# A change to a kernel

A Trainium2 kernel in raw Bass. Each change is traced through the code before it is run; then its result is given, and at the end why.

## The inputs

From the reference program:

~~~python
kernel_name = 'mk_gnn_resnorm_d2_gnn_r8_28f723'
~~~

The reference program's inputs, by name, type and shape:

~~~text
x: float32 [6250, 128]
src: int32 [100000]
dst: int32 [100000]
edge_weight: float32 [100000]
L0_gnn_W1: float32 [128, 128]
L0_gnn_b1: float32 [128]
L0_gnn_W2: float32 [256, 128]
L0_gnn_b2: float32 [128]
L0_gnn_W3: float32 [128, 128]
L0_gnn_b3: float32 [128]
L1_gnn_W: float32 [128, 128]
L1_gnn_b: float32 [128]
~~~

## The kernel

This version passes the check below. Parts that the changes do not touch are left out, as marked.

~~~python
import concourse.bass as bass
from concourse import mybir
from contextlib import ExitStack
P = 128
D = 128
N = 6250
E = 100000
H = -(-N // P)
NP = P * H
HX = -(-H // 4) * 4
GT = 4
GE = GT * P
TA = 2 * GT
PA = 98
T = PA * TA
EP = T * P
G = T // GT
# ... lines 18 to 25 stand in the diff
LASTE = E - (PA - 1) * EPA
CH = 7
CN = CH * P
NORM = [8, 8, 8, 8, 8, 6, 3]
NC = len(NORM)
XL = 16
NBK = H
SL = 3
CK = 2
FR = P
K = T // CK
GK = GT // CK
# ... lines 38 to 40 left out
NF = K
NPAIR = NF + NBK - 1
PU = 20
PL = 10
# ... lines 45 to 55 stand in the diff
THIRD = 1.0 / 3.0
NB = -(-H // GT)
LO = 64
# ... lines 59 to 66 stand in the diff
F32 = mybir.dt.float32
I32 = mybir.dt.int32
U8 = mybir.dt.uint8
BF = mybir.dt.bfloat16
def gnn_kernel(nc, x, src, dst, edge_weight, W1, b1, W2, b2, W3, b3, WL, bL, out):
    ds = bass.ds
    IOA = bass.IndirectOffsetOnAxis
    with ExitStack() as ctx:
        def sb(name, shape, dt=F32):
            return ctx.enter_context(nc.sbuf_tensor(name, shape, dt))
        def psum(name, shape):
            return ctx.enter_context(nc.psum_tensor(name, shape, F32))
        def sem(name):
            return ctx.enter_context(nc.semaphore(name))
        def dram(name, shape, dt=F32):
            return nc.dram_tensor(name, shape, dt, kind="Internal").ap()
        q_tab = dram("q_tab", [NP, D])
        seg_tab = dram("seg_tab", [EP, D])
        p_tab = dram("p_tab", [HX * P, D])
# ... lines 86 to 88 left out
        seg_row_tab = dram("seg_row_tab", [G, 2, GE], U8)
# ... lines 90 to 92 left out
        after = sb("after", [P, P])
# ... lines 94 to 98 left out
        iota_p = sb("iota_p", [P, 1])
        iota_f = sb("iota_f", [P, P])
        node_id = sb("node_id", [P, H])
        diff = sb("diff", [P, P])
# ... lines 103 to 111 stand in the diff
        is_last = sb("is_last", [P, 1])
# ... lines 113 to 130 left out
        qg = whole[:, 3 * HX * D:3 * HX * D + RING * GE].rearrange("p (r t d) -> p r t d", t=GT, d=D)
# ... lines 132 to 146 left out
        blk_t = sb("blk_t", [P, T])
        src_ti = sb("src_ti", [P, T], I32)
        late = sb("late", [P, 2, T])
        w_t, slot_t = late[:, 0, :], late[:, 1, :]
# ... lines 151 to 167 left out
        part = sb("part", [P, max(NORM), 6])
        mv = sb("mv", [P, H, 2])
        std = sb("std", [P, H])
# ... lines 171 to 185 stand in the diff
        begin = sb("begin", [NBK, 1])
# ... lines 187 to 193 left out
        slot_cols = slot_vals[:, :, :].rearrange("p k v -> p (k v)")
        run = sb("run", [P, 2, GE])
        run_e = sb("run_e", [P, UN, GT, D])
        l1 = lambda at, n: whole[:, at:at + n]
        loaded = l1(2 * GT * 132, PL * RW).rearrange("p (r w) -> p r w", w=RW)
        pick = l1(HX * D, 2 * CK * GK * SLOTS).rearrange("p (s j e) -> p s j e", s=2, j=CK)
        fat = l1(HX * D + 2 * GT * SLOTS, RR * RW).rearrange("p (r w) -> p r w", w=RW)
        node_hot = l1(HX * D, PS * SL * P).rearrange("p (r q n) -> p r q n", q=SL, n=P)
        later = junk[0:WIDE, :, :].rearrange("p t d -> p (t d)").bitcast(BF)[:, 0:2 * GK * FR].rearrange("p (s c j) -> p s c j", s=2, c=GK)
# ... lines 203 to 215 stand in the diff
        rel_rows = m1[:, :, :].rearrange("p a e -> p (a e)").bitcast(U8)
# ... lines 217 to 224 left out
        hot = [c for a in (win[:, :, :, :].rearrange("p a t d -> p (a t d)"), oh[:, :, :].rearrange("p a e -> p (a e)"),
# ... lines 226 to 228 left out
        m1_ps = psum("m1_ps", [P, 2, GE])
        z_ps = psum("z_ps", [P, 2, GE])
        t_ps = psum("t_ps", [P, 2, GE])
        s_ps = psum("s_ps", [P, 2, GE])
# ... lines 233 to 239 left out
        COUNT, MANY = GT * NBK, GT * NBK + GK * NBK
        firsts_bank, step_bank = s_ps[0:WIDE, 0, 0:K], s_ps[0:WIDE, 0, 0:K]
        begin_bank, passed_bank = s_ps[0:NBK, 1, 0:1], t_ps[:, 0, 0:NPAIR]
        fat_bank = [z_ps, t_ps]
# ... lines 244 to 250 stand in the diff
        pads_set = sem("pads_set")
        dst_ld, src_ld, w_ld, wt_ld = map(sem, ("dst_ld", "src_ld", "w_ld", "wt_ld"))
        x_ld = [sem(f"x_ld{k}") for k in range(-(-H // XL))]
        consts_a, consts = sem("consts_a"), sem("consts")
        dve_own, counted = sem("dve_own"), sem("counted")
# ... lines 256 to 259 left out
        src_ready, tr_out, tr_copied = sem("src_ready"), sem("tr_out"), sem("tr_copied")
# ... lines 261 to 264 left out
        tile_rows = [sem(f"tile_rows{k}") for k in range(len(edge_rows))]
# ... lines 266 to 276 stand in the diff
        turn_done, passed_ps, pairs_done, blocks_done = map(sem, ("turn_done", "passed_ps", "pairs_done", "blocks_done"))
        fat_zero = sem("fat_zero")
        q_ld = [sem(f"q_ld{s}") for s in range(RING)]
        oh_done, m1_done, relu1, z_done, relu2, run_done, t_done, run_ev = map(
            sem, ("oh_done", "m1_done", "relu1", "z_done", "relu2", "run_done", "t_done", "run_ev"))
# ... lines 282 to 286 left out
        rel_ready, perm_step, perm_ready, vals_ps, vals_in = map(sem, ("rel_ready", "perm_step", "perm_ready", "vals_ps", "vals_in"))
# ... lines 288 to 291 left out
        fat_st = [sem(f"fat_st{s}") for s in range(RR)]
# ... lines 293 to 295 left out
        def grp(i, r, n=UN):
# ... lines 297 to 311 stand in the diff
        node = lambda a: a.rearrange("(h p) d -> p h d", p=P)
        block = ctx.enter_context(nc.Block())
        @block.gpsimd
        def _(pool):
            nc.gpsimd.memset(ident[:], 0.0).then_inc(consts_a, 1)
            nc.gpsimd.memset(shift[:], 0.0).then_inc(consts_a, 1)
# ... lines 318 to 324 stand in the diff
            nc.gpsimd.iota(lasts[:, TA:TA + 1], pattern=[[0, 1]], base=0, channel_multiplier=TA, **kw).then_inc(consts, 1)
# ... lines 326 to 338 stand in the diff
                                    pattern=[[1, P]], channel_multiplier=-1).then_inc(consts, 1)
            nc.gpsimd.affine_select(out=shift[:], in_=shift[:], compare_op=ALU.not_equal, fill=1.0, base=-1,
                                    pattern=[[-1, P]], channel_multiplier=1).then_inc(consts, 1)
            nc.gpsimd.affine_select(out=corner[:], in_=corner[:], compare_op=ALU.not_equal, fill=1.0, base=1 - P,
                                    pattern=[[1, P]], channel_multiplier=P).then_inc(consts, 1)
            pool.wait_ge(consts, CONSTS - 1)
            nc.gpsimd.affine_select(out=diff[:], in_=ident[:], compare_op=ALU.not_equal, fill=-1.0, base=-1,
                                    pattern=[[1, P]], channel_multiplier=-1).then_inc(consts, 1)
# ... lines 347 to 350 left out
            for c in range(CH):
                k = c % len(edge_rows)
                pool.wait_ge(tile_found, c + 1)
                if c >= len(edge_rows):
                    pool.wait_ge(counted, c - len(edge_rows) + 1)
                for h in range(CH):
# ... lines 357 to 372 stand in the diff
            pool.wait_ge(fat_zero, 1)
            for k in range(K):
# ... lines 375 to 378 left out
                pool.indirect_dma_start(tab[:, :], IOA(ap=row_at[0:FR, k:k + 1], axis=0), fat[0:FR, k % RR, :], None).then_inc(fat_st[k % RR], 16)
        @block.sync
        def _(sp):
# ... lines 382 to 398 left out
            for a, sbuf in ((seg_row_tab[:, 0, :], rel_u8), (seg_row_tab[:, 1, :], cont_u8)):
                sp.dma_start(a.rearrange("(p q) e -> p q e", p=PA),
                             sbuf[:, :].rearrange("p (q e) -> p q e", e=GE)).then_inc(tabs_st, 16)
            sp.wait_ge(base_ld, 16)
            sp.dma_start(base_row[:, :], base_tab[:, :]).then_inc(base_ld, 16)
            for k in range(HX // GT):
                sp.wait_ge(pq_sb, 2 * k + 2)
# ... lines 406 to 414 stand in the diff
            bases = {}
            def windows(table, g):
                if g % 2 == 0:
                    _, bases[0] = nc.values_load_multi_w_load_instructions(
                        base_row[0:1, GT * g:GT * (g + 2)], engines=bass.OrderedEngineSet([mybir.EngineType.SP]), min_val=0, max_val=NP,
# ... lines 420 to 444 stand in the diff
                         rel_rows[:, 0:full_rows * P].rearrange("p (j e) -> p j e", e=P)).then_inc(rel_st, 16)
            sp.dma_start(rel_tab[full_rows * P:SL * K, :], rel_rows[0:SL * K - full_rows * P, full_rows * P:(full_rows + 1) * P]).then_inc(rel_st, 16)
# ... lines 447 to 486 left out
        def _(act):
# ... lines 488 to 547 left out
            def run_copy(i, r):
                act.wait_ge(t_done, grp(i, r) + 1)
                if old(i, r - UN):
                    act.wait_ge(run_st[r % UN], 16 * i_of(i, r))
                nc.scalar.activation(run_e[:, r % UN, :, :], t_ps[:, r % 2, :].rearrange("p (t d) -> p t d", d=D), ACT.Copy).then_inc(run_ev, 1)
            def store(i, r):
# ... lines 554 to 573 stand in the diff
                nc.scalar.activation(std[:, cols], mv[:, cols, 1], ACT.Sqrt, bias=eps[:]).then_inc(std_done, 1)
# ... lines 575 to 632 left out
        def _(dve):
# ... lines 634 to 640 left out
            V.memset(dst_i[96:PA, LASTE:], N).then_inc(pads_set, 1)
            V.memset(src_i[96:PA, LASTE:], N).then_inc(pads_set, 1)
            V.memset(w_a[96:PA, LASTE:], 0.0).then_inc(pads_set, 1)
# ... lines 644 to 650 stand in the diff
# ... lines 651 to 655 left out
            dve.wait_ge(consts, CONSTS)
# ... lines 657 to 738 left out
            places(0, 0, SPLIT * CH, (SPLIT + 1) * CH)
            one_hots(range(SPLIT * CH))
            for c in range(SPLIT + 1, CH):
# ... lines 742 to 779 stand in the diff
                    dve.wait_ge(p_ps, HX // GT)
                    link(V.tensor_scalar(src_hi[:], src_ti[:, 0:T], 8, None, ALU.logical_shift_right))
                    V.tensor_scalar(vals[:, :, 0], rel_t[:], float(RELS), None, ALU.mult)
                if part == 1:
                    V.tensor_scalar(vals[:, :, 1], src_hi[:], 256.0, None, ALU.mult)
                    link(V.scalar_tensor_tensor(vals[:, :, 2], src_hi[:], -256.0, src_ti[:, 0:T], ALU.mult, ALU.add))
                if part == 2:
                    link(V.tensor_copy(w_hi, w_t[:]))
                    link(V.tensor_tensor(w_rest[:], w_t[:], w_hi, ALU.subtract))
# ... lines 789 to 828 stand in the diff
                if old(i, r - 2, RING):
                    dve.wait_ge(t_done, grp(i, r - 2, RING) + 1)
                first = 0.0
# ... lines 832 to 863 stand in the diff
# ... lines 864 to 866 left out
# ... lines 867 to 881 stand in the diff
                link(last)
                for h in range(NORM[c]):
                    last = V.bn_aggr(mv[:, norm_cols[c].start + h, :], part[:, h, :])
                last.then_inc(var_done, 1)
            def scales(n, c):
# ... lines 887 to 889 left out
# ... lines 890 to 896 stand in the diff
# ... lines 897 to 901 left out
            V.tensor_tensor_scan(total[:], lots[:], lots[:], 0.0, ALU.add, ALU.max).then_inc(sums_done, 1)
# ... lines 903 to 907 left out
            V.tensor_scalar(moved[:], moved[:], begin[:, :], None, ALU.add).then_inc(moved_done, 1)
            link(V.tensor_scalar(last_f[:], total[:, K - 1:K], begin[:, :], -1.0, ALU.add, ALU.add))
            link(V.tensor_scalar(last_i[:], last_f[:], 0.0, None, ALU.max))
            link(V.tensor_scalar(last_i[:], last_i[:], 7, None, ALU.logical_shift_right))
# ... lines 912 to 918 stand in the diff
            dve.wait_ge(rel_split, 1)
            V.scalar_tensor_tensor(slot_vals[:, :, 0], rel_f[:], -float(RELS), slot_vals[:, :, 0], ALU.mult, ALU.add).then_inc(rel_split, 1)
# ... lines 921 to 1032 left out
        def _(pe):
# ... lines 1034 to 1118 left out
            for b in range(HX // GT):
                if b >= len(place_ps):
                    pe.wait_ge(p_ev, b - len(place_ps) + 1)
                for j in range(GT):
# ... lines 1123 to 1179 stand in the diff
            pe.wait_ge(tr_copied, 3)
            def second(i, r):
                s = r % 2
                pe.wait_ge(relu1, grp(i, r, RING) + 1)
                if old(i, r - 2, RING):
                    pe.wait_ge(run_done, grp(i, r - 2, RING) + 1)
                mm(z_ps[:, s, :], lhsT=w3[:], rhs=m1[:, s, :], start=True, stop=True).then_inc(z_done, 1)
            def by_edge(i, r):
                s = r % 2
                pe.wait_ge(run_done, grp(i, r, RING) + 1)
                if old(i, r - 2, RING):
                    pe.wait_ge(run_ev, grp(i, r - 2, RING) + 1)
                for j in range(GT):
# ... lines 1193 to 1209 stand in the diff
            mm(begin_bank, lhsT=after[0:NBK, 0:NBK], rhs=total[:, K - 1:K], start=True, stop=True).then_inc(begin_ps, 1)
            pe.wait_ge(moved_done, 1)
            mm(step_bank, lhsT=diff_w[:], rhs=moved[:], start=True, stop=True).then_inc(step_ps, 1)
            pe.wait_ge(turn_done, 1)
            pe.wait_ge(run_ev, G)
            mm(passed_bank, lhsT=ones[0:NBK, :], rhs=passed[:], start=True, stop=True).then_inc(passed_ps, 1)
# ... lines 1216 to 1295 left out
~~~

## The check

Each version is built for the chip and then run in the instruction-level simulator with its race detector on. The run must end, and the outputs must be finite and agree with the reference within bounds. A version can fail by a data race, a semaphore race, a deadlock, NaN or inf, wrong values, a read of memory that it has not written, or a refusal by the build. The simulator fills memory that was never written with NaN and refuses most reads of bytes that still belong to an earlier tile. The race detector takes semaphore waits and drains, with what follows from them, as order. Queue order serves between TensorE's matmuls and transposes, except in the row-tile case below; on another engine it does not order a compute instruction's write after an earlier compute instruction's read, whatever the distance. It also counts as data races, when nothing orders them, two engines on one PSUM bank and 32-partition quadrant, reads included; two matmuls from different row tiles of one tiling mode into one bank and quadrant; and two Pool instructions in which different Q7 cores both read or both write the same 16 partitions, the cores being counted from each operand's start partition. A wait on an engine's compute instruction covers its earlier compute instructions. Most reads of SBUF or PSUM bytes last written under another tensor's name are refused, padding included.

## Change 1, to the kernel above

~~~diff
--- before.py
+++ after.py
@@ -18,8 +18,8 @@
 UN = 4
 IT = G // UN
 RING = 3 * UN
-RB = 6
-LATE = 2
+RB = 3 * UN
+AHEAD = 3
 ITR = G // RING
 EPA = TA * P
 LASTN = N - (H - 1) * P
@@ -45,11 +45,9 @@
 PS = 5
 AHEAD = 4
 RR = 8
-SLOT_STEPS = 3
-SB = 4
-ST = SB * GT
+SLOT_STEPS = 5
+ST = 2 * GT
 NV = 6
-PERM_LAG = 6
 PERM_STEPS = 4
 RELS = 8192
 ROUND = 12582912.0
@@ -59,8 +57,8 @@
 WIDE = LO + NBK
 SPLIT = 4
 EPS = 1e-5
-WEIGHTS, CONSTS = 6, 14
-assert sum(NORM) == H and SPLIT * CH % GT == 0 and H == CH * CH and G % UN == 0 and NPAIR % PU == 0 and CK * P + (SL - 1) * NBK <= SL * FR and RR % (2 * GK) == 0 and G % SB == 0 and RING % SB == 0 and N < RELS and 0 < LASTE <= EPA and 0 < LASTN <= P
+WEIGHTS, CONSTS = 6, 13
+assert sum(NORM) == H and SPLIT * CH % GT == 0 and H == CH * CH and G % UN == 0 and NPAIR % PU == 0 and CK * P + (SL - 1) * NBK <= SL * FR and RR % (2 * GK) == 0 and G % 2 == 0 and RING % UN == 0 and UN % 2 == 0 and N < RELS and 0 < LASTE <= EPA and 0 < LASTN <= P
 ALU = mybir.AluOpType
 ACT = mybir.ActivationFunctionType
 AX_X = mybir.AxisListType.X
@@ -103,9 +101,7 @@
         scratch = sb("scratch", [P, NPAIR])
         after_b = sb("after_b", [P, P], BF)
         ones_b = sb("ones_b", [P, P], BF)
-        three_b = sb("three_b", [P, P], BF)
-        unit_b = sb("unit_b", [P, GK * NBK], BF)
-        keep = sb("keep", [P, GK, NBK + 1])
+        keep = sb("keep", [P, 2 * GK, NBK + 1])
         after_w = sb("after_w", [NBK, WIDE])
         diff_w = sb("diff_w", [NBK, WIDE])
         step_b = sb("step_b", [WIDE, K], BF)
@@ -171,15 +167,15 @@
         rstd = sb("rstd", [P, H])
         shift_by = sb("shift_by", [P, H])
         eps = sb("eps", [P, 1])
-        row_bc = sb("row_bc", [P, RB, 2 * GE], U8)
+        row_bc = sb("row_bc", [P, UN, 2 * GE], U8)
         win = sb("win", [P, UN, GT, D])
         oh = sb("oh", [P, 2, GE])
         junk = sb("junk", [P, GT, P])
-        blk_oh = sb("blk_oh", [P, 2, GT, NBK], BF)
-        third = sb("third", [P, GK * NBK])
-        rows3 = sb("rows3", [P, GK, NBK + 1])
-        first_b = sb("first_b", [P, 2, GK, NBK + 1], BF)
-        _, picked = (scratch[:, k * GT * NBK:(k + 1) * GT * NBK].rearrange("p (t b) -> p t b", b=NBK) for k in range(2))
+        blk_oh = sb("blk_oh", [P, 4, GT, NBK], BF)
+        third = sb("third", [P, 2, GK * NBK])
+        rows3 = sb("rows3", [P, 2 * GK, NBK + 1])
+        first = sb("first", [P, 2 * GK, NBK + 1])
+        picked = scratch[:, 0:2 * GT * NBK].rearrange("p (t b) -> p t b", b=NBK)
         many = whole[0:NBK, 4 * HX * D:4 * HX * D + K]
         firsts, step_hi = (whole[0:WIDE, 4 * HX * D + k * K:4 * HX * D + (k + 1) * K] for k in (1, 2))
         lots, total, moved, passed = (whole[0:NBK, 3 * HX * D + k * NPAIR:3 * HX * D + k * NPAIR + (K, K, K, NPAIR)[k]] for k in range(4))
@@ -203,13 +199,15 @@
         row_at = sb("row_at", [P, K], I32)
         free0 = 2 * HX * D
         vals = l1(free0, T * NV // 2).bitcast(BF).rearrange("p (t v) -> p t v", v=NV)
-        row_hot = l1(free0 + T * NV // 2, ST * P // 2).bitcast(BF).rearrange("p (t r) -> p t r", r=P)
-        slot_hot = l1(free0 + T * NV // 2 + ST * P // 2, ST * SL * NV // 2).bitcast(BF).rearrange("p (t q v) -> p t q v", q=SL, v=NV)
-        free1 = free0 + T * NV // 2 + ST * P // 2 + ST * SL * NV // 2
+        row_hot = l1(free0 + T * NV // 2, ST * P).bitcast(BF).rearrange("p (s t r) -> p s t r", s=2, r=P)
+        slot_hot = l1(free0 + T * NV // 2 + ST * P, ST * SL * NV).bitcast(BF).rearrange("p (s t q v) -> p s t q v", s=2, q=SL, v=NV)
+        free1 = free0 + T * NV // 2 + ST * P + ST * SL * NV
         src_hi = l1(free1, T).bitcast(I32)
         w_rest = l1(free1 + T, T)
         slot_third, slot_row, slot_q = (l1(free1 + 2 * T + k * ST, ST) for k in range(3))
         q_hot = l1(free1 + 2 * T + 3 * ST, ST * SL).rearrange("p (t q) -> p t q", q=SL)
+        edge_oh = l1(HX * D, 4 * GE).rearrange("p (r e) -> p r e", e=GE)
+        edge_row = l1(HX * D + 4 * GE, RB * GE // 2).bitcast(U8).rearrange("p (r e) -> p r e", e=2 * GE)
         after_l1 = 3 * HX * D + 4 * NPAIR
         comb_i, rel_i = (l1(after_l1 + k * SL * K, SL * K).bitcast(I32) for k in range(2))
         rel_f = l1(after_l1 + 2 * SL * K, SL * K)
@@ -244,7 +242,7 @@
         sum_bank = [a[:, k, 0:D] for a in (m1_ps, z_ps, t_ps) for k in range(2)][:PS]
         VALS = MANY + GK
         VG = GK * SL * NV
-        vals_of = lambda s: s_ps[:, s, VALS:VALS + SB // 2 * VG]
+        vals_bank = s_ps[:, :, VALS:VALS + VG]
         rel_banks = [z_ps[:, 0, :], z_ps[:, 1, :], m1_ps[:, 0, :]]
         lasts_v = lambda c: s_ps[:, c % 2, 0:CH * (TA + 1)].rearrange("p (h k) -> p h k", k=TA + 1)
         end_ps, in_col_ps, col_full_ps = s_ps[:, 1, 0:H], s_ps[:, 0, 0:H], s_ps[:, 0, H:2 * H]
@@ -266,11 +264,10 @@
         start_done, start_next = sem("start_done"), sem("start_next")
         full_done, full_sum = sem("full_done"), sem("full_sum")
         places_done, hot_done, placed_ps, placed = map(sem, ("places_done", "hot_done", "placed_ps", "placed"))
-        row_ld = [sem(f"row_ld{s}") for s in range(RB)]
+        row_ld = [sem(f"row_ld{s}") for s in range(RB // 2)]
         win_ld = [sem(f"win_ld{s}") for s in range(UN)]
         p_ps, p_ev, p_st = map(sem, ("p_ps", "p_ev", "p_st"))
         blk_done, slot_ps, slot_step, slot_done, many_ev = map(sem, ("blk_done", "slot_ps", "slot_step", "slot_done", "many_ev"))
-        first_done, occ_ps = sem("first_done"), sem("occ_ps")
         xw_st = sem("xw_st")
         lots_done, firsts_ps, sums_done, begin_ps, moved_done, step_ps, step_done = map(
             sem, ("lots_done", "firsts_ps", "sums_done", "begin_ps", "moved_done", "step_ps", "step_done"))
@@ -297,15 +294,15 @@
             return n * i + r
         def i_of(i, r, n=UN):
             return n // UN * i + r // UN
+        def pair(i, w, n=RING):
+            return n // 2 * i + w
         def runs(i, r, n=UN):
             return not isinstance(i, int) or 0 <= n * i + r < G
         def old(i, r, n=UN):
             return not isinstance(i, int) or n * i + r >= 0
-        def turn_of(i, r):
-            return RING // SB * i + r // SB
-        ROWS0 = [len(range(r, G, RB)) for r in range(RB)]
+        ROWS0 = [len(range(r, G // 2, RB // 2)) for r in range(RB // 2)]
         WINS0 = [len(range(r, G, UN)) for r in range(UN)]
-        PAIRS0 = [16 * (ROWS0[r] + (IT if r < UN else 0)) for r in range(RB)] + [16 * GT * (WINS0[r] + IT) for r in range(UN)]
+        PAIRS0 = [16 * (ROWS0[r] + (IT if r < UN else 0)) for r in range(RB // 2)] + [16 * GT * (WINS0[r] + IT) for r in range(UN)]
         def batch(b):
             return range(b * GT, min(H, (b + 1) * GT))
         tiles = tab.rearrange("(f p) w -> f p w", p=P)
@@ -318,7 +315,6 @@
             nc.gpsimd.memset(corner[:], 0.0).then_inc(consts_a, 1)
             nc.gpsimd.memset(ones[:], 1.0).then_inc(consts_a, 1)
             nc.gpsimd.memset(eps[:], EPS).then_inc(consts_a, 1)
-            nc.gpsimd.memset(three_b[:], 0.0).then_inc(consts_a, 1)
             kw = dict(allow_small_or_imprecise_dtypes=True)
             nc.gpsimd.iota(chunk_at[:], pattern=[[CN, CH]], base=0, channel_multiplier=0, **kw).then_inc(consts, 1)
             nc.gpsimd.iota(iota_n[:], pattern=[[1, CN]], base=0, channel_multiplier=0, **kw).then_inc(consts, 1)
@@ -326,13 +322,11 @@
             nc.gpsimd.iota(node_id[:], pattern=[[P, H]], base=0, channel_multiplier=1, **kw).then_inc(consts, 1)
             nc.gpsimd.iota(iota_p[:], pattern=[[0, 1]], base=0, channel_multiplier=1, **kw).then_inc(consts, 1)
             nc.gpsimd.iota(iota_f[:], pattern=[[1, P]], base=0, channel_multiplier=0, **kw).then_inc(consts, 1)
-            pool.wait_ge(consts_a, 6)
+            pool.wait_ge(consts_a, 5)
             nc.gpsimd.affine_select(out=ident[:], in_=ident[:], compare_op=ALU.not_equal, fill=1.0, base=0,
                                     pattern=[[-1, P]], channel_multiplier=1).then_inc(consts, 1)
             nc.gpsimd.affine_select(out=is_last[:], in_=ones[:, 0:1], compare_op=ALU.is_ge, fill=0.0, base=1 - NBK,
                                     pattern=[[0, 1]], channel_multiplier=1).then_inc(consts, 1)
-            nc.gpsimd.affine_select(out=three_b[:], in_=three_b[:], compare_op=ALU.not_equal, fill=float(SL), base=0,
-                                    pattern=[[-1, P]], channel_multiplier=1).then_inc(consts, 1)
             nc.gpsimd.affine_select(out=after_b[:], in_=ones[:], compare_op=ALU.is_gt, fill=0.0, base=0,
                                     pattern=[[1, P]], channel_multiplier=-1).then_inc(consts, 1)
             nc.gpsimd.affine_select(out=after[:], in_=ones[:], compare_op=ALU.is_gt, fill=0.0, base=0,
@@ -357,16 +351,17 @@
                     pool.indirect_dma_start(edge_rows[k][:, h, :], None, dst_tab[:, :],
                                             IOA(ap=tile_i[:, c * CH + h:c * CH + h + 1], axis=0)).then_inc(tile_rows[k], 16)
             pool.wait_ge(q_st, 16 * (HX // GT))
-            pool.wait_ge(tr_copied, 1)
-            for g in range(G):
-                if g >= RING:
-                    pool.wait_ge(m1_done, g - RING + 1)
-                for j in range(GT):
-                    t = GT * g + j
-                    pool.indirect_dma_start(qg[:, g % RING, j, :], None, q_tab[:, :], IOA(ap=src_ti[:, t:t + 1], axis=0)).then_inc(q_ld[g % RING], 16)
+            pool.wait_ge(p_ev, HX // GT)
+            for u in range(G // 2):
+                if u >= AHEAD:
+                    pool.wait_ge(m1_done, 2 * (u - AHEAD) + 2)
+                for g in (2 * u, 2 * u + 1):
+                    for j in range(GT):
+                        t = GT * g + j
+                        pool.indirect_dma_start(qg[:, g % RING, j, :], None, q_tab[:, :], IOA(ap=src_ti[:, t:t + 1], axis=0)).then_inc(q_ld[g % RING], 16)
             for s in range(UN):
                 pool.wait_ge(run_st[s], 16 * IT)
-            pool.wait_ge(vals_ps, G)
+            pool.wait_ge(vals_ps, G // 2)
             for h in range(H):
                 pool.indirect_dma_start(rows[:, h, :], None, seg_tab[:, :],
                                         IOA(ap=end_i[:, h:h + 1], axis=0)).then_inc(seg_ld[chunk_of[h]], 16)
@@ -406,9 +401,10 @@
                 b = min(H, (k + 1) * GT)
                 sp.dma_start(node(q_tab[k * GT * P:b * P, :]), q_sb[:, k * GT:b, :]).then_inc(q_st, 16)
             sp.wait_ge(tabs_st, 32)
-            def rows0(g):
-                sp.dma_start(row_bc[:, g % RB, :], seg_row_tab.rearrange("g a e -> g (a e)")[g:g + 1, :]
-                             .to_broadcast([P, 2 * GE])).then_inc(row_ld[g % RB], 16)
+            def rows0(u):
+                a = 2 * u % RB
+                sp.dma_start(edge_row[:, a:a + 2, :].rearrange("p s e -> p (s e)"), seg_row_tab.rearrange("(u s) a e -> u (s a e)", s=2)[u:u + 1, :]
+                             .to_broadcast([P, 4 * GE])).then_inc(row_ld[u % (RB // 2)], 16)
             def rows1(g):
                 sp.dma_start(row_bc[:, g % UN, 0:GK * SLOTS], rel_tab.rearrange("(g k) e -> g (k e)", k=GK * SL)[g:g + 1, :]
                              .to_broadcast([P, GK * SLOTS])).then_inc(row_ld[g % UN], 16)
@@ -420,25 +416,26 @@
                         skip_runtime_bounds_check_because="a count of segments opened before a tile is below the count of nodes")
                 for j in range(GT):
                     sp.dma_start(win[:, g % UN, j, :], table[ds(bases[0][GT * (g % 2) + j], P), :]).then_inc(win_ld[g % UN], 16)
-            sp.wait_ge(counted, CH)
-            for r in range(RB):
-                rows0(r)
             for b in range(HX // GT):
                 sp.wait_ge(p_ev, b + 1)
                 sp.dma_start(p_tab.rearrange("(h p) d -> p h d", p=P)[:, b * GT:(b + 1) * GT, :], p_sb[:, b * GT:(b + 1) * GT, :]).then_inc(p_st, 16)
             sp.wait_ge(p_st, 16 * (HX // GT))
             sp.wait_ge(base_ld, 32)
-            for r in range(UN):
-                windows(p_tab, r)
-            for g in range(G + LATE):
-                if g + UN < G:
-                    sp.wait_ge(m1_done, g + 1)
+            rows0(0)
+            for g in range(UN):
+                windows(p_tab, g)
+            for u in range(1, RB // 2):
+                rows0(u)
+            for v in range(G // 2 + 2):
+                if 2 * v + UN < G:
+                    sp.wait_ge(m1_done, 2 * v + 2)
                     sp.sem_inc(sp_waited, 1)
-                    windows(p_tab, g + UN)
-                if LATE <= g and g - LATE + RB < G:
-                    sp.wait_ge(run_done, g - LATE + 1)
+                    for g in (2 * v + UN, 2 * v + UN + 1):
+                        windows(p_tab, g)
+                if v >= 2 and 2 * (v - 2) + RB < G:
+                    sp.wait_ge(run_done, 2 * (v - 2) + 2)
                     sp.sem_inc(sp_waited, 1)
-                    rows0(g - LATE + RB)
+                    rows0(v - 2 + RB // 2)
             sp.wait_ge(rel_rows_done, len(rel_banks))
             full_rows = SL * K // P
             sp.dma_start(rel_tab[0:full_rows * P, :].rearrange("(j p) e -> p j e", p=P),
@@ -554,20 +551,29 @@
                 act.wait_ge(run_ev, grp(i, r) + 1)
                 act.dma_start(seg_tab.rearrange("(g t e) d -> g e t d", e=P, t=GT)[ds(grp(i, r), 1)].rearrange("a e t d -> (a e) t d"),
                               run_e[:, r % UN, :, :]).then_inc(run_st[r % UN], 16)
-            def many_copy(i, r):
-                act.wait_ge(slot_done, grp(i, r) + 1)
-                nc.scalar.activation(many[:, ds(GK * grp(i, r), GK)], s_ps[0:NBK, r % 2, MANY:MANY + GK], ACT.Copy).then_inc(many_ev, 1)
-            def step0(i, r):
-                for part, lag in ((relu_1, 2), (relu_2, 3), (run_copy, 4), (many_copy, 2), (store, 4)):
-                    if runs(i, r - lag):
-                        part(i, r - lag)
-            for r in range(UN):
-                step0(0, r)
-            with act.Fori(1, IT) as i:
-                for r in range(UN):
-                    step0(i, r)
-            for r in range(4):
-                step0(IT, r)
+            def many_copy(i, w):
+                act.wait_ge(slot_ps, pair(i, w, UN) + 1)
+                nc.scalar.activation(many[:, ds(2 * GK * pair(i, w, UN), 2 * GK)].rearrange("p (s c) -> p s c", s=2),
+                                     s_ps[0:NBK, :, MANY:MANY + GK], ACT.Copy).then_inc(many_ev, 1)
+            def step0(i, w):
+                for h in range(2):
+                    for part, lag in ((relu_1, 1), (relu_2, 2)):
+                        if runs(i, 2 * (w - lag)):
+                            part(i, 2 * (w - lag) + h)
+                if runs(i, 2 * (w - 1)):
+                    many_copy(i, w - 1)
+                for h in range(2):
+                    if runs(i, 2 * (w - 3)):
+                        run_copy(i, 2 * (w - 3) + h)
+                        store(i, 2 * (w - 3) + h)
+            for i in range(2):
+                for w in range(UN // 2):
+                    step0(i, w)
+            with act.Fori(2, IT) as i:
+                for w in range(UN // 2):
+                    step0(i, w)
+            for w in range(3):
+                step0(IT, w)
             def roots(n, c):
                 act.wait_ge(var_done, n * NC + c + 1)
                 cols = norm_cols[c]
@@ -644,7 +650,6 @@
             V.memset(x_sb[:, H - 1:HX, :], 0.0).then_inc(pads_set, 1)
             V.memset(col_off_i[:, H:], 0)
             V.memset(ones_b[:], 1.0)
-            V.memset(unit_b[:], 1.0 / P)
             V.memset(keep[:, :, 1:], 1.0)
             V.memset(keep[:, :, 0:1], 0.0)
             V.memset(rows3[:, :, 0:1], 0.0)
@@ -742,38 +747,39 @@
                 count(c)
             places(1, SPLIT * CH, H, H)
             one_hots(range(SPLIT * CH, H))
-            def one_hot(i, r):
-                s = r % 2
-                dve.wait_ge(row_ld[r % RB], 16 * (RING // RB * i + r // RB + 1))
-                if old(i, r - 2, RING):
-                    dve.wait_ge(m1_done, grp(i, r - 2, RING) + 1)
-                V.tensor_scalar(oh[:, s, :], row_bc[:, r % RB, 0:GE], iota_p[:], None, ALU.is_equal).then_inc(oh_done, 1)
-            def block_hot(i, r):
-                s = r % 2
-                if old(i, r - 2, RING):
-                    dve.wait_ge(slot_ps, grp(i, r - 2, RING) + 1)
-                V.tensor_tensor(blk_oh[:, s, :, :], iota_f[:, 0:NBK].unsqueeze(1).to_broadcast([P, GT, NBK]),
-                                blk_t[:, ds(GT * grp(i, r, RING), GT)].unsqueeze(2).to_broadcast([P, GT, NBK]), ALU.is_equal).then_inc(blk_done, 1)
-            def rows_of(i, r):
-                s = r % 2
-                dve.wait_ge(slot_ps, grp(i, r, RING) + 1)
-                V.tensor_scalar(third[:], s_ps[:, s, COUNT:COUNT + GK * NBK], THIRD, ROUND, ALU.mult, ALU.add).then_inc(slot_step, 1)
-            def firsts_of(i, r):
-                step = SLOT_STEPS * grp(i, r, RING)
+            def one_hot(i, w):
+                dve.wait_ge(row_ld[w % (RB // 2)], 16 * (i + w // (RB // 2) + 1))
+                if old(i, 2 * w - UN, RING):
+                    dve.wait_ge(m1_done, 2 * pair(i, w - 2) + 2)
+                a, b = 2 * w % 4, 2 * w % RB
+                V.tensor_scalar(edge_oh[:, a:a + 2, :], edge_row[:, b:b + 2, 0:GE], iota_p[:], None, ALU.is_equal).then_inc(oh_done, 1)
+            def block_hot(i, w):
+                a = 2 * w % 4
+                if old(i, 2 * w - UN, RING):
+                    dve.wait_ge(slot_ps, pair(i, w - 2) + 1)
+                V.tensor_tensor(blk_oh[:, a:a + 2, :, :].rearrange("p s t b -> p (s t) b"), iota_f[:, 0:NBK].unsqueeze(1).to_broadcast([P, 2 * GT, NBK]),
+                                blk_t[:, ds(2 * GT * pair(i, w), 2 * GT)].unsqueeze(2).to_broadcast([P, 2 * GT, NBK]), ALU.is_equal).then_inc(blk_done, 1)
+            def slots_of(i, w):
+                step = SLOT_STEPS * pair(i, w)
+                a = 2 * w % 4
+                dve.wait_ge(slot_ps, pair(i, w) + 1)
+                V.tensor_scalar(third[:, :, :], s_ps[:, :, COUNT:COUNT + GK * NBK], 1.0, THIRD, ALU.add, ALU.mult).then_inc(slot_step, 1)
                 dve.wait_ge(slot_step, step + 1)
-                V.tensor_scalar(rows3[:, :, 1:], third[:, :].rearrange("p (c b) -> p c b", b=NBK), ROUND, None, ALU.subtract
+                V.tensor_scalar(rows3[:, :, 1:], third[:, :, :].rearrange("p s (c b) -> p (s c) b", b=NBK), ROUND, ROUND, ALU.add, ALU.subtract
                                 ).then_inc(slot_step, 1)
                 dve.wait_ge(slot_step, step + 2)
-                if old(i, r - 2, RING):
-                    dve.wait_ge(occ_ps, grp(i, r - 2, RING) + 1)
-                V.tensor_tensor_scan(first_b[:, r % 2, :, :].rearrange("p c b -> p (c b)"), keep[:, :, :].rearrange("p c b -> p (c b)"),
-                                     rows3[:, :, :].rearrange("p c b -> p (c b)"), 0.0, ALU.mult, ALU.add).then_inc(first_done, 1)
-            def slots_of(i, r):
-                s = r % 2
-                dve.wait_ge(occ_ps, grp(i, r, RING) + 1)
-                V.tensor_tensor(picked[:, :, :], s_ps[:, s, 0:GT * NBK].rearrange("p (t b) -> p t b", b=NBK), blk_oh[:, s, :, :], ALU.mult).then_inc(slot_step, 1)
-                dve.wait_ge(slot_step, SLOT_STEPS * grp(i, r, RING) + SLOT_STEPS)
-                V.tensor_reduce(slot_t[:, ds(GT * grp(i, r, RING), GT)], picked[:, :, :], axis=AX_X, op=ALU.add).then_inc(slot_done, 1)
+                V.tensor_tensor_scan(first[:, :, :].rearrange("p c b -> p (c b)"), keep[:, :, :].rearrange("p c b -> p (c b)"),
+                                     rows3[:, :, :].rearrange("p c b -> p (c b)"), 0.0, ALU.mult, ALU.add).then_inc(slot_step, 1)
+                dve.wait_ge(slot_step, step + 3)
+                for s in range(2):
+                    last = V.scalar_tensor_tensor(picked[:, GT * s:GT * (s + 1), :].rearrange("p (c t) b -> p c t b", t=CK),
+                                                  first[:, GK * s:GK * (s + 1), 0:NBK].unsqueeze(2).to_broadcast([P, GK, CK, NBK]), float(SL),
+                                                  s_ps[:, s, 0:GT * NBK].rearrange("p (c t b) -> p c t b", t=CK, b=NBK), ALU.mult, ALU.add)
+                last.then_inc(slot_step, 1)
+                dve.wait_ge(slot_step, step + 4)
+                V.tensor_tensor(picked[:, :, :], picked[:, :, :], blk_oh[:, a:a + 2, :, :].rearrange("p s t b -> p (s t) b"), ALU.mult).then_inc(slot_step, 1)
+                dve.wait_ge(slot_step, step + 5)
+                V.tensor_reduce(slot_t[:, ds(2 * GT * pair(i, w), 2 * GT)], picked[:, :, :], axis=AX_X, op=ALU.add).then_inc(slot_done, 1)
             def values_split(part):
                 w_hi, w_mid = vals[:, :, 3], vals[:, :, 4]
                 if part == 0:
@@ -789,40 +795,31 @@
                 if part == 3:
                     link(V.tensor_copy(w_mid, w_rest[:]))
                     link(V.tensor_tensor(vals[:, :, 5], w_rest[:], w_mid, ALU.subtract))
-            def batch_of_slots(i, r):
-                return slot_t[:, ds(ST * turn_of(i, r), ST)]
-            def slot_thirds(i, r):
-                dve.wait_ge(slot_done, grp(i, r, RING) + SB)
-                V.tensor_scalar(slot_third[:], batch_of_slots(i, r), -1.0, THIRD, ALU.add, ALU.mult).then_inc(perm_step, 1)
-            def slot_rows(i, r):
-                dve.wait_ge(perm_step, PERM_STEPS * turn_of(i, r) + 1)
+            def slots_placed(i, w):
+                step = PERM_STEPS * pair(i, w)
+                s = w % 2
+                at = slot_t[:, ds(ST * pair(i, w), ST)]
+                dve.wait_ge(slot_done, pair(i, w) + 1)
+                V.tensor_scalar(slot_third[:], at, -1.0, THIRD, ALU.add, ALU.mult).then_inc(perm_step, 1)
+                dve.wait_ge(perm_step, step + 1)
                 V.tensor_scalar(slot_row[:], slot_third[:], ROUND, ROUND, ALU.add, ALU.subtract).then_inc(perm_step, 1)
-            def slot_columns(i, r):
-                dve.wait_ge(perm_step, PERM_STEPS * turn_of(i, r) + 2)
-                V.scalar_tensor_tensor(slot_q[:], slot_row[:], -float(SL), batch_of_slots(i, r), ALU.mult, ALU.add).then_inc(perm_step, 1)
-            def slot_hots(i, r):
-                dve.wait_ge(perm_step, PERM_STEPS * turn_of(i, r) + 3)
+                dve.wait_ge(perm_step, step + 2)
+                V.scalar_tensor_tensor(slot_q[:], slot_row[:], -float(SL), at, ALU.mult, ALU.add).then_inc(perm_step, 1)
+                if old(i, 2 * (w - 2), RING):
+                    dve.wait_ge(vals_ps, pair(i, w - 2) + 1)
+                V.tensor_tensor(row_hot[:, s, :, :], iota_f[:, :].unsqueeze(1).to_broadcast([P, ST, P]),
+                                slot_row[:, :].unsqueeze(2).to_broadcast([P, ST, P]), ALU.is_equal)
+                dve.wait_ge(perm_step, step + 3)
                 V.tensor_tensor(q_hot[:, :, :], iota_f[:, 0:SL].unsqueeze(1).to_broadcast([P, ST, SL]),
                                 slot_q[:, :].unsqueeze(2).to_broadcast([P, ST, SL]), ALU.is_equal).then_inc(perm_step, 1)
-            def slot_values(i, r):
-                dve.wait_ge(perm_step, PERM_STEPS * turn_of(i, r) + 4)
-                if old(i, r - SB, RING):
-                    dve.wait_ge(vals_ps, SB * turn_of(i, r))
-                V.tensor_tensor(slot_hot[:, :, :, :], vals[:, ds(ST * turn_of(i, r), ST), :].unsqueeze(2).to_broadcast([P, ST, SL, NV]),
-                                q_hot[:, :, :].unsqueeze(3).to_broadcast([P, ST, SL, NV]), ALU.mult)
-            def group_rows(i, r):
-                k = r % SB
-                if old(i, r - SB, RING):
-                    dve.wait_ge(vals_ps, grp(i, r - SB, RING) + 1)
-                V.tensor_tensor(row_hot[:, GT * k:GT * (k + 1), :], iota_f[:, :].unsqueeze(1).to_broadcast([P, GT, P]),
-                                slot_row[:, GT * k:GT * (k + 1)].unsqueeze(2).to_broadcast([P, GT, P]), ALU.is_equal).then_inc(perm_ready, 1)
-            def values_sum(i, r, s):
-                dve.wait_ge(vals_ps, grp(i, r, RING) + SB - 1 + s)
-                of_turn = slot_cols[:, ds(2 * SL * GK * SB * turn_of(i, r), 2 * SL * GK * SB)]
-                V.tensor_reduce(of_turn.rearrange("p (m s c) -> p m s c", s=2, c=2 * SL * GK)[:, :, s, :],
-                                vals_of(s).rearrange("p (m c v) -> p m c v", m=SB // 2, v=NV // 2), axis=AX_X, op=ALU.add).then_inc(vals_in, 1)
-            def turns(i, r):
-                return r % SB == 0 and runs(i, r, RING)
+                dve.wait_ge(perm_step, step + 4)
+                V.tensor_tensor(slot_hot[:, s, :, :, :], vals[:, ds(ST * pair(i, w), ST), :].unsqueeze(2).to_broadcast([P, ST, SL, NV]),
+                                q_hot[:, :, :].unsqueeze(3).to_broadcast([P, ST, SL, NV]), ALU.mult).then_inc(perm_ready, 1)
+            def values_sum(i, w):
+                dve.wait_ge(vals_ps, pair(i, w) + 1)
+                n = 2 * SL * GK
+                V.tensor_reduce(slot_cols[:, ds(2 * n * pair(i, w), 2 * n)].rearrange("p (s c) -> p s c", s=2),
+                                vals_bank.rearrange("p s (c v) -> p s c v", v=NV // 2), axis=AX_X, op=ALU.add).then_inc(vals_in, 1)
             def scan(i, r):
                 s = r % 2
                 dve.wait_ge(relu2, grp(i, r, RING) + 1)
@@ -832,32 +829,20 @@
                 if old(i, r - 1, RING):
                     dve.wait_ge(run_done, grp(i, r, RING))
                     first = run[:, 1 - s, GE - 1:GE]
-                V.tensor_tensor_scan(run[:, s, :], row_bc[:, r % RB, GE:2 * GE], z_ps[:, s, :], first, ALU.mult, ALU.max).then_inc(run_done, 1)
-            def step0(i, r):
-                b = r - PERM_LAG
-                if runs(i, r - 1, RING):
-                    one_hot(i, r - 1)
-                if runs(i, r - 4, RING):
-                    scan(i, r - 4)
-                if runs(i, r - 2, RING):
-                    slots_of(i, r - 2)
-                if runs(i, r - 1, RING):
-                    rows_of(i, r - 1)
-                for bank in range(2):
-                    if turns(i, b - SB + 1 - bank):
-                        values_sum(i, b - SB + 1 - bank, bank)
-                if runs(i, r - 1, RING):
-                    firsts_of(i, r - 1)
-                if runs(i, r, RING):
-                    block_hot(i, r)
-                if turns(i, b):
-                    slot_thirds(i, b)
-                    slot_rows(i, b)
-                    slot_columns(i, b)
-                    slot_hots(i, b)
-                    slot_values(i, b)
-                if runs(i, b, RING):
-                    group_rows(i, b)
+                V.tensor_tensor_scan(run[:, s, :], edge_row[:, r % RB, GE:2 * GE], z_ps[:, s, :], first, ALU.mult, ALU.max).then_inc(run_done, 1)
+            def step0(i, w):
+                if runs(i, 2 * (w - 3), RING):
+                    values_sum(i, w - 3)
+                if runs(i, 2 * (w - 1), RING):
+                    slots_of(i, w - 1)
+                if runs(i, 2 * (w - 2), RING):
+                    for h in range(2):
+                        scan(i, 2 * (w - 2) + h)
+                if runs(i, 2 * (w + 1), RING):
+                    one_hot(i, w + 1)
+                    block_hot(i, w + 1)
+                if runs(i, 2 * (w - 1), RING):
+                    slots_placed(i, w - 1)
             V.memset(after_w[:], 0.0)
             link(V.memset(diff_w[:], 0.0))
             for a in (0, LO):
@@ -867,15 +852,18 @@
             by_tile(2, [rel_t[:, :]])
             link(V.tensor_scalar(blk_i[:], src_ti[:, 0:T], 7, None, ALU.logical_shift_right))
             link(V.tensor_copy(blk_t[:], blk_i[:]))
-            for r in range(RING):
-                step0(0, r)
-                if r < PERM_LAG - 2:
-                    values_split(r)
+            for k in range(4):
+                values_split(k)
+            dve.wait_ge(p_st, 16 * (HX // GT))
+            one_hot(0, 0)
+            block_hot(0, 0)
+            for w in range(RING // 2):
+                step0(0, w)
             with dve.Fori(1, ITR) as i:
-                for r in range(RING):
-                    step0(i, r)
-            for r in range(G - RING * ITR + PERM_LAG + SB + 1):
-                step0(ITR, r)
+                for w in range(RING // 2):
+                    step0(i, w)
+            for w in range((G - RING * ITR) // 2 + 3):
+                step0(ITR, w)
             def moments(c, v):
                 for h in range(NORM[c]):
                     last = V.bn_stats(part[:, h, :], v[:, h, :])
@@ -890,7 +878,7 @@
                 V.scalar_tensor_tensor(shift_by[:, cols], mv[:, cols, 0], -1.0, rstd[:, cols], ALU.mult, ALU.mult).then_inc(rstd_done, 1)
             dve.wait_ge(m1_done, G)
             dve.wait_ge(t_done, G)
-            dve.wait_ge(many_ev, G)
+            dve.wait_ge(many_ev, G // 2)
             link(V.tensor_scalar(many[:], many[:], 1.0, THIRD, ALU.add, ALU.mult))
             V.tensor_scalar(lots[:], many[:], ROUND, ROUND, ALU.add, ALU.subtract).then_inc(lots_done, 1)
             dve.wait_ge(lots_done, 1)
@@ -912,7 +900,7 @@
             link(V.tensor_copy(last_f[:], last_i[:]))
             link(V.tensor_tensor(turn[:], last_f[:], iota_p[0:NBK, :], ALU.add))
             V.tensor_scalar(passed[:], iota_n[0:NBK, 0:NPAIR], turn[:, :], None, ALU.is_gt).then_inc(turn_done, 1)
-            dve.wait_ge(vals_in, 2 * G // SB)
+            dve.wait_ge(vals_in, G // 2)
             link(V.tensor_copy(comb_i[:], slot_vals[:, :, 0]))
             link(V.tensor_scalar(rel_i[:], comb_i[:], RELS.bit_length() - 1, None, ALU.logical_shift_right))
             V.tensor_copy(rel_f[:], rel_i[:]).then_inc(rel_split, 1)
@@ -1123,57 +1111,48 @@
                     h = b * GT + j
                     last = nc.tensor.transpose(place_ps[b % len(place_ps)][:, j * P:(j + 1) * P], compact_T[0][:, h * P:(h + 1) * P], ident[:])
                 last.then_inc(p_ps, 1)
-            def values(i, r):
-                k, s = r % SB, r % 2
-                behind = grp(i, r + PERM_LAG - 2, RING) + 1
-                if isinstance(i, int):
-                    behind = min(G, behind)
-                pe.wait_ge(slot_done, behind)
-                pe.wait_ge(many_ev, behind)
-                if old(i, r - SB, RING):
-                    pe.wait_ge(vals_in, 2 * turn_of(i, r) - 1 + s)
-                pe.wait_ge(perm_ready, grp(i, r, RING) + 1)
-                of_chunk = vals_of(s)[:, k // 2 * VG:(k // 2 + 1) * VG].rearrange("p (c v) -> p c v", c=GK)
-                for c in range(GK):
-                    for j in range(CK):
-                        t = GT * k + CK * c + j
-                        last = mm(of_chunk[:, c, :], lhsT=row_hot[:, t, :], rhs=slot_hot[:, t, :, :].rearrange("p q v -> p (q v)"),
-                                  start=j == 0, stop=j == CK - 1)
+            def values(i, w):
+                if old(i, 2 * (w - 1), RING):
+                    pe.wait_ge(vals_in, pair(i, w - 1) + 1)
+                pe.wait_ge(perm_ready, pair(i, w) + 1)
+                for s in range(2):
+                    of_chunk = vals_bank[:, s, :].rearrange("p (c v) -> p c v", c=GK)
+                    for c in range(GK):
+                        for j in range(CK):
+                            t = GT * s + CK * c + j
+                            last = mm(of_chunk[:, c, :], lhsT=row_hot[:, w % 2, t, :], rhs=slot_hot[:, w % 2, t, :, :].rearrange("p q v -> p (q v)"),
+                                      start=j == 0, stop=j == CK - 1)
                 last.then_inc(vals_ps, 1)
-            def slots(i, r):
-                s = r % 2
-                pe.wait_ge(blk_done, grp(i, r, RING) + 1)
-                if old(i, r - 2, RING):
-                    pe.wait_ge(slot_done, grp(i, r - 2, RING) + 1)
-                    pe.wait_ge(many_ev, grp(i, r - 2, RING) + 1)
-                by_chunk = blk_oh[:, s, :, :].rearrange("p (c t) b -> p t c b", t=CK)
-                flat = blk_oh[:, s, :, :].rearrange("p t b -> p (t b)")
-                occ = s_ps[:, s, 0:GT * NBK]
-                count = s_ps[:, s, COUNT:COUNT + GK * NBK].rearrange("p (c b) -> p c b", b=NBK)
-                mm(count, lhsT=ones_b[:], rhs=by_chunk[:, 0], start=True, stop=False)
-                mm(count, lhsT=ones_b[:], rhs=by_chunk[:, 1], start=False, stop=False)
-                mm(count, lhsT=ones_b[:], rhs=unit_b[:, :].rearrange("p (c b) -> p c b", b=NBK), start=False, stop=True)
-                for c in range(GK):
-                    for j in range(CK):
-                        mm(s_ps[0:NBK, s, MANY + c:MANY + c + 1], lhsT=blk_oh[:, s, CK * c + j, :], rhs=ones_b[:, 0:1], start=j == 0, stop=j == CK - 1)
-                mm(occ, lhsT=after_b[:], rhs=flat, start=True, stop=False)
-                mm(occ.rearrange("p (c t b) -> p t c b", t=CK, b=NBK)[:, 1], lhsT=ones_b[:], rhs=by_chunk[:, 0], start=False, stop=False).then_inc(slot_ps, 1)
-            def firsts_added(i, r):
-                s = r % 2
-                pe.wait_ge(first_done, grp(i, r, RING) + 1)
-                occ = s_ps[:, s, 0:GT * NBK].rearrange("p (c t b) -> p c t b", t=CK, b=NBK)
-                mm(occ, lhsT=three_b[:], rhs=first_b[:, s, :, 0:NBK].unsqueeze(2).to_broadcast([P, GK, CK, NBK]), start=False, stop=True).then_inc(occ_ps, 1)
+            def slots(i, w):
+                pe.wait_ge(blk_done, pair(i, w) + 1)
+                if old(i, 2 * (w - 1), RING):
+                    pe.wait_ge(slot_done, pair(i, w - 1) + 1)
+                    pe.wait_ge(many_ev, pair(i, w - 1) + 1)
+                for s in range(2):
+                    hot = blk_oh[:, 2 * w % 4 + s, :, :]
+                    by_chunk = hot.rearrange("p (c t) b -> p t c b", t=CK)
+                    flat = hot.rearrange("p t b -> p (t b)")
+                    occ = s_ps[:, s, 0:GT * NBK]
+                    count = s_ps[:, s, COUNT:COUNT + GK * NBK].rearrange("p (c b) -> p c b", b=NBK)
+                    mm(count, lhsT=ones_b[:], rhs=by_chunk[:, 0], start=True, stop=False)
+                    mm(count, lhsT=ones_b[:], rhs=by_chunk[:, 1], start=False, stop=True)
+                    for c in range(GK):
+                        for j in range(CK):
+                            mm(s_ps[0:NBK, s, MANY + c:MANY + c + 1], lhsT=hot[:, CK * c + j, :], rhs=ones_b[:, 0:1], start=j == 0, stop=j == CK - 1)
+                    mm(occ, lhsT=after_b[:], rhs=flat, start=True, stop=False)
+                    last = mm(occ.rearrange("p (c t b) -> p t c b", t=CK, b=NBK)[:, 1], lhsT=ones_b[:], rhs=by_chunk[:, 0], start=False, stop=True)
+                last.then_inc(slot_ps, 1)
             def gathered(i, r):
                 s = r % 2
                 pe.wait_ge(q_ld[r % RING], 16 * GT * (i + r // RING + 1))
                 pe.wait_ge(win_ld[r % UN], 16 * GT * (i_of(i, r, RING) + 1))
-                pe.wait_ge(oh_done, grp(i, r, RING) + 1)
+                pe.wait_ge(oh_done, pair(i, r // 2) + 1)
                 if old(i, r - 2, RING):
                     pe.wait_ge(relu1, grp(i, r - 2, RING) + 1)
                 for j in range(GT):
                     c = slice(j * P, (j + 1) * P)
                     mm(m1_ps[:, s, c], lhsT=qg[:, r % RING, j, :], rhs=ident[:], start=True, stop=False)
-                    last = mm(m1_ps[:, s, c], lhsT=win[:, r % UN, j, :], rhs=oh[:, s, c], start=False, stop=True)
+                    last = mm(m1_ps[:, s, c], lhsT=win[:, r % UN, j, :], rhs=edge_oh[:, r % UN, c], start=False, stop=True)
                 last.then_inc(m1_done, 1)
             pe.wait_ge(late_ld, 32)
             pe.wait_ge(placed, H)
@@ -1193,17 +1172,22 @@
                     c = slice(j * P, (j + 1) * P)
                     last = nc.tensor.transpose(t_ps[:, s, c], run[:, s, c], ident[:])
                 last.then_inc(t_done, 1)
-            def step0(i, r):
-                for part, lag in ((gathered, 2), (firsts_added, 2), (values, PERM_LAG + 1), (slots, 1), (second, 3), (by_edge, 4)):
-                    if runs(i, r - lag, RING):
-                        part(i, r - lag)
-            for r in range(RING):
-                step0(0, r)
+            def step0(i, w):
+                for part, lag in ((gathered, 0), (second, 1), (by_edge, 2)):
+                    if runs(i, 2 * (w - lag), RING):
+                        for h in range(2):
+                            part(i, 2 * (w - lag) + h)
+                if runs(i, 2 * (w - 2), RING):
+                    values(i, w - 2)
+                if runs(i, 2 * w, RING):
+                    slots(i, w)
+            for w in range(RING // 2):
+                step0(0, w)
             with pe.Fori(1, ITR) as i:
-                for r in range(RING):
-                    step0(i, r)
-            for r in range(G - RING * ITR + PERM_LAG + 1):
-                step0(ITR, r)
+                for w in range(RING // 2):
+                    step0(i, w)
+            for w in range((G - RING * ITR) // 2 + 2):
+                step0(ITR, w)
             pe.wait_ge(lots_done, 1)
             mm(firsts_bank, lhsT=after_w[:], rhs=lots[:], start=True, stop=True).then_inc(firsts_ps, 1)
             pe.wait_ge(sums_done, 1)
~~~

### Trace

1. The diff, in order.
 - Constants: RB=12, `AHEAD = 3`, SLOT_STEPS=5, ST=8, CONSTS=13. SB, PERM_LAG and LATE go.
 - Buffers: three_b and unit_b go. keep, rows3, first, third and picked become pair-sized. blk_oh, row_hot and slot_hot get two slots of a pair each.
 - edge_oh and edge_row are carved from `whole`. row_bc shrinks to UN rows.
 - vals_bank covers both s_ps banks. There are six row_ld semaphores; first_done and occ_ps go.
 - Pool: gathers run by pairs. SP: rows0 by pairs, windows by pairs.
 - ACT: many_copy by pairs waits on slot_ps, with a new step0.
 - DVE: one_hot, block_hot, slots_of, slots_placed, values_sum and scan are reordered by pairs.
 - PE: values, slots and gathered work by pairs with a new step0.

2. Numbers: H=49, HX=52, T=784, G=196, IT=49, ITR=16, K=392, GK=2, NBK=49. There are 98 pairs, 6 per ring. The tail G-RING*ITR is 4 groups, or 2 pairs.

3. AHEAD: the first constants set 3, but the context line `AHEAD = 4` after PS overrides it. Pool at u=4 waits m1_done>=2. Its slots are groups 8 and 9 of 12. The first reuse is u=6 (groups 12, 13 into slots 0, 1), waiting m1_done>=6, which covers groups 0 to 5. That closes it.

4. Space in `whole`: edge_oh starts at 6656 and takes 2048 words, to 8704. edge_row takes 12*256=3072 words, to 11776. free0 is 13312, so there is no overlap with vals. row_hot takes 1024 words = 2048 bf16 = 2*8*128, and slot_hot 144 words = 288 bf16 = 2*8*3*6. free1 equals the old value. Are the earlier contents of the edge area still read by a store? SP waits p_st in full before `rows0(0)`, and DVE waits p_st before `one_hot(0, 0)`. The printed lines close this for the p_tab stores.

5. CONSTS: the removed three_b memset took consts_a from 6 to 5, and its affine_select took consts from 14 to 13. Both waits follow.

6. Row ring: one_hot(i,w) waits `16 * (i + w // 6 + 1)`. Pair 0 needs 16; pair 6 (i=1, w=0) needs 32 on semaphore 0. rows0 for pair 6 is issued at v=2 after run_done>=2, so both scans that read pair 0 have ended; its one_hot preceded them on DVE. Closed. rows1 keeps using row_ld[0..3], and PAIRS0 counts ROWS0 with the length 6.

7. Is there a deadlock? PE step w runs gathered(w), second(w-1), by_edge(w-2), values(w-2), slots(w).
 - gathered(w) needs one_hot(w), which DVE issues at step w-1 (pair 0 in the prologue).
 - by_edge(w-2) needs the scans of DVE step w, which follow slots_of(w-1), which needs PE's slots(w-1) of step w-1.
 - values(w-2) needs slots_placed(w-2) of DVE step w-1.
 - slots(w) needs slot_done and many_ev of pair w-1, from step w of DVE and ACT.
 - DVE values_sum(w-3) needs PE values of step w-1.
 - ACT run_copy(w-3) needs t_done of PE step w-1.
 There is no cycle. The tails: PE runs w=0,1,2,3, so values(1) is pair 97 at w=3. DVE runs w=0..4, so values_sum(1) comes at w=4. ACT runs IT with w=0..2, and many_copy of pair 97 has been issued at w=0. These close.

8. Slot arithmetic: third = (count+1)/3, then rounded. Counts 0, 1, 3, 4 give 0.33, 0.67, 1.33, 1.67, hence 0, 1, 1, 2, which is the ceiling. rows3 is scanned with keep into first, and picked = 3*first + occ, times blk_oh. That matches what three_b did. slot_step is 5 per pair: third, rows3, scan, the second scalar_tensor_tensor, and the multiply. The count is right.

9. PSUM s_ps: occ at 0:196, count at 196:294, many at 294:296, vals at 296:332 of 512. Does PE's values(w-2) write these banks while DVE reads them in slots_of(w-1)? values waits for no slot_done, but by_edge(w-2) before it on PE waits run_done of the scans that DVE issues after slots_of(w-1). That covers DVE. For ACT, by_edge also waits run_ev of pair w-3, and ACT's run_copy(w-3) comes after many_copy(w-1). Those earlier PE waits order ACT's read as well, once w reaches 3. At w=2 (pair 0 for by_edge) `old` is false, so no run_ev wait stands before values(0), while many_copy(1) reads both banks. ACT issues many_copy(1) in its step 2 after relu_2(0), and PE's scan wait only implies relu2. Nothing printed orders many_copy(1) with values(0), a first suspicion of a bank conflict.

10. ACT against DVE on the same banks. The old many_copy waited `slot_done`, so DVE had finished with the bank. The new one is `act.wait_ge(slot_ps, pair(i, w, UN) + 1)`, and DVE's slots_of starts with `dve.wait_ge(slot_ps, pair(i, w) + 1)`. For pair 0 both wait for slot_ps>=1. ACT reads `s_ps[0:NBK, :, MANY:MANY + GK]`: partitions 0-48, quadrants 0 and 1, both banks. DVE reads `s_ps[:, :, COUNT:...]` on all partitions, both banks, and later `s_ps[:, s, 0:GT * NBK]`.

11. Does another wait order the two? ACT's step 1 before many_copy(0) has the relu_1 parts of pair 0, which follow m1_done; PE issues gathered(0) before slots(0), so nothing of slots_of is implied. For a middle pair w-1, relu_2(w-2) follows z_done(w-2), whose PE wait on run_done reaches scans of pair w-4 only, which DVE issued at step w-2, before slots_of(w-1). On DVE no line of slots_of waits many_ev; PE's slots does, and DVE's next slots_of follows that, but not this one. relu_1 and relu_2 have unprinted bodies, yet they are not altered, and slot_step and slot_done have no printed ACT wait left.

12. The Trainium skill's PSUM page counts a ScalarE read with a VectorE read on one bank and quadrant as a collision even at disjoint columns. The check counts it as a race. The pair is unordered from pair 0 to pair 97.

13. Weighing: the unordered ACT and DVE reads of s_ps after slot_ps are met on every pair, and the PE write of values(0) against many_copy(1) is a second, weaker one. Space, counts, arithmetic and progress all close. The forecast is a data race on PSUM banks at the first pair.

Verdict before the run: it fails with a data race (chance of passing: 4 in 100).

### Result

The version was refused by the build.

~~~text
AssertionError: scalar_tensor_tensor: in0 lowers to [[200, 128], [50, 2], [0, 2], [1, 49]], which has 3 free dimensions of more than one element; the compiler back end takes at most two besides the partition dimension (contiguous dimensions merge: slice or rearrange the operand so that they do, or issue one scalar_tensor_tensor per outer index) (the compiler back end: "ScalarTensorTensor instruction requires 2D or 3D inputs")
  line 638, in gnn_kernel: @block.vector
  line 861, in _: step0(0, w)
  line 837, in step0: slots_of(i, w - 1)
  line 775, in slots_of: last = V.scalar_tensor_tensor(picked[:, GT * s:GT * (s + 1), :].rearrange("p (c t) b -> p c t b", t=CK),
~~~

## Trying a fix

In `slots_of`, operand `first[:, GK * s:GK * (s + 1), 0:NBK]`, broadcast over CK, lowers to [50, 2], [0, 2], [1, 49]: the 50-word rows hold 49 used words and CK has step 0, so nothing merges. The change's new `scalar_tensor_tensor` therefore exceeds two free dimensions; a repair issues one per chunk. Three PSUM overlaps would surface next. The trace's steps 9 to 12 name two: `many_copy` must wait for `slot_done`, and `values` for the next pair's `many_ev`. A third: after `values(p)`, PE runs `slots(p + 2)`, whose waits do not cover `values_sum(p)`, although both use s_ps. Waiting there for `slot_ps` of pair p + 2 orders them; moving `values_sum` behind `slots_of` instead would let it meet `many_copy`.

~~~diff
--- before.py
+++ after.py
@@ -553,5 +553,5 @@
                               run_e[:, r % UN, :, :]).then_inc(run_st[r % UN], 16)
             def many_copy(i, w):
-                act.wait_ge(slot_ps, pair(i, w, UN) + 1)
+                act.wait_ge(slot_done, pair(i, w, UN) + 1)
                 nc.scalar.activation(many[:, ds(2 * GK * pair(i, w, UN), 2 * GK)].rearrange("p (s c) -> p s c", s=2),
                                      s_ps[0:NBK, :, MANY:MANY + GK], ACT.Copy).then_inc(many_ev, 1)
@@ -773,7 +773,8 @@
                 dve.wait_ge(slot_step, step + 3)
                 for s in range(2):
-                    last = V.scalar_tensor_tensor(picked[:, GT * s:GT * (s + 1), :].rearrange("p (c t) b -> p c t b", t=CK),
-                                                  first[:, GK * s:GK * (s + 1), 0:NBK].unsqueeze(2).to_broadcast([P, GK, CK, NBK]), float(SL),
-                                                  s_ps[:, s, 0:GT * NBK].rearrange("p (c t b) -> p c t b", t=CK, b=NBK), ALU.mult, ALU.add)
+                    for c in range(GK):
+                        last = V.scalar_tensor_tensor(picked[:, GT * s + CK * c:GT * s + CK * (c + 1), :],
+                                                      first[:, GK * s + c, 0:NBK].unsqueeze(1).to_broadcast([P, CK, NBK]), float(SL),
+                                                      s_ps[:, s, CK * NBK * c:CK * NBK * (c + 1)].rearrange("p (t b) -> p t b", b=NBK), ALU.mult, ALU.add)
                 last.then_inc(slot_step, 1)
                 dve.wait_ge(slot_step, step + 4)
@@ -817,4 +818,8 @@
                                 q_hot[:, :, :].unsqueeze(3).to_broadcast([P, ST, SL, NV]), ALU.mult).then_inc(perm_ready, 1)
             def values_sum(i, w):
+                behind = pair(i, w) + 3
+                if isinstance(i, int):
+                    behind = min(G // 2, behind)
+                dve.wait_ge(slot_ps, behind)
                 dve.wait_ge(vals_ps, pair(i, w) + 1)
                 n = 2 * SL * GK
@@ -1115,4 +1120,8 @@
                 if old(i, 2 * (w - 1), RING):
                     pe.wait_ge(vals_in, pair(i, w - 1) + 1)
+                behind = pair(i, w) + 2
+                if isinstance(i, int):
+                    behind = min(G // 2, behind)
+                pe.wait_ge(many_ev, behind)
                 pe.wait_ge(perm_ready, pair(i, w) + 1)
                 for s in range(2):
~~~

Each of the four instructions per pair now has two free dimensions, [0, 2] and [1, 49], and only the last raises `slot_step`, so five per pair still holds. The added waits reach back to instructions of earlier steps or to DVE's `slots_of` of the same step, so no cycle appears, and the cap of 98 serves the tail. What remains open is the left-out code: aliases in `whole`, and `src_ti` without the old `tr_copied` wait. A pass is somewhat more likely than not. Chance of passing: 62 in 100.

The patched version passed the check.

The run confirms that the build takes the per-chunk instruction and that nothing further fails; the patched version was not run on a chip. The patch cures the fault for the check. The three wait changes follow from the printed lines, with the left-out bodies of `relu_1` and `relu_2` read as steps 9 and 11 read them, but no run tested them alone. The one in `many_copy` gives up its overlap with `slots_of`. The forecast omits one same-step wait: `pe.wait_ge(many_ev, behind)` waits for ACT's `many_copy` of that step.

## Why change 1 failed

The rule is the build's, given in its message: a `scalar_tensor_tensor` operand may keep at most two free dimensions of more than one element after contiguous ones merge. Before the change PE formed this sum. `firsts_added` passed the same broadcast of `first_b` as the moving operand of a matmul with `three_b`, which the build accepted, so no `scalar_tensor_tensor` met that view.

On a chip. The build refuses this version, so no program exists and nothing reaches a chip.

On a chip. The build refuses this version, so no program exists and nothing reaches a chip.

The trace in hindsight. Step 8 stopped short. Its arithmetic holds, but it approved the `scalar_tensor_tensor` on arithmetic alone and never lowered its operands. Step 13 and the verdict therefore named the wrong kind of failure: a data race instead of a refusal by the build.

Step 11 also miscounts. `second` waits `run_done` for `r - 2`, so relu_2(w-2) implies the scans of pair w-3, not w-4. DVE issues these in its step w-1, still before slots_of(w-1), so the conclusion stands.

The ACT and DVE conflict of steps 10 to 12 and the PE conflict of step 9 follow from the printed waits and the same reading of the left-out `relu_1` and `relu_2`, but no run showed them, because the build stopped first. The trace missed a third of this kind: values_sum(w-3) reads `vals_bank` while PE may write slots(w-1). The patched version orders all three with its waits on `slot_done`, `many_ev` and `slot_ps`.

To carry over. When a change adds a `scalar_tensor_tensor`, write each operand's [step, count] list, drop dimensions of one element and merge contiguous ones. By the build's message at most two may remain besides the partition dimension.
